# A change to a kernel

A Trainium2 kernel in raw Bass. Each change is traced through the code before it is run; then its result is given, and at the end why.

## The inputs

From the reference program:

~~~python
kernel_name = 'mk_xattn_seq_d4_seqx_r8_e28e34'
~~~

The reference program's inputs, by name, type and shape:

~~~text
x: float32 [128, 64, 128]
ctx_1024: float32 [128, 64, 128]
L0_xattn_Wq: float32 [128, 128]
L0_xattn_bq: float32 [128]
L0_xattn_Wk: float32 [128, 128]
L0_xattn_bk: float32 [128]
L0_xattn_Wv: float32 [128, 128]
L0_xattn_bv: float32 [128]
L0_xattn_Wo: float32 [128, 128]
L0_xattn_bo: float32 [128]
L0_xattn_ln1_g: float32 [128]
L0_xattn_ln1_b: float32 [128]
L0_xattn_W1: float32 [128, 512]
L0_xattn_b1: float32 [512]
L0_xattn_W2: float32 [512, 128]
L0_xattn_b2: float32 [128]
L0_xattn_ln2_g: float32 [128]
L0_xattn_ln2_b: float32 [128]
L1_xattn_Wq: float32 [128, 128]
L1_xattn_bq: float32 [128]
L1_xattn_Wk: float32 [128, 128]
L1_xattn_bk: float32 [128]
L1_xattn_Wv: float32 [128, 128]
L1_xattn_bv: float32 [128]
L1_xattn_Wo: float32 [128, 128]
L1_xattn_bo: float32 [128]
L1_xattn_W1: float32 [128, 512]
L1_xattn_b1: float32 [512]
L1_xattn_W2: float32 [512, 128]
L1_xattn_b2: float32 [128]
L2_xattn_Wt: float32 [128, 128]
L2_xattn_bt: float32 [128]
L2_xattn_Wv: float32 [128, 128]
L2_xattn_bv: float32 [128]
L2_xattn_Wg: float32 [128, 256]
L2_xattn_bg: float32 [128]
L2_xattn_gamma: float32 [128]
L2_xattn_beta: float32 [128]
L3_xattn_wq: float32 [128, 1024]
L3_xattn_wk: float32 [128, 1024]
L3_xattn_wv: float32 [128, 1024]
L3_xattn_wo: float32 [1024, 128]
L3_xattn_norm_w: float32 [128]
~~~

## The kernel

This version passes the check below. Parts that the changes do not touch are left out, as marked.

~~~python
from contextlib import ExitStack
import concourse.bass as bass
from concourse import mybir
F32 = mybir.dt.float32
BF16 = mybir.dt.bfloat16
ALU = mybir.AluOpType
ACT = mybir.ActivationFunctionType
AX = mybir.AxisListType
P = 128
B, L = 128, 64
GB = 8
TOK = GB * L
CH = TOK // P
G = B // GB
FT = 4
PAIRS = 8
LN_EPS = 1e-5
RMS_EPS = 1e-6
SCALE8 = 8.0 ** -0.5
NBANK = 8
NSLOT = 4
NSLOT_T = 2
DEPTH = 4
VEC = {n: i for i, n in enumerate(
# ... lines 25 to 27 left out
SQ = ["Wq0", "Wk0", "Wv0", "Wo0", "Wq1", "Wk1", "Wv1", "Wo1", "WtT", "WvisT", "WgtT", "WgvT"]
WCOL = {n: i * P for i, n in enumerate(SQ)}
# ... lines 30 to 34 left out
WCOLS = _at
CCOL = {"ident": 0, "causal": 128, "m_sa": 192, "m_c": 196, "m_a": 200, "m_v": 202}
CCOLS = 202 + 128
def order(phase):
    chain = [("load",)]
    for l in range(2):
        chain += [("qk", l), ("v", l)] + [("att", l, s) for s in range(GB + DEPTH)]
        chain += [("attout", l)]
        if l == 0:
            chain += [("lnT", 0), ("lnF", 0)]
        chain += [("ffn", l)]
        if l == 0:
            chain += [("lnT", 1), ("lnF", 1)]
    tail = [("vis",), ("tp",), ("agree",), ("gate",), ("lnT", 2), ("lnF", 2)]
    kv = [("k3", p) for p in range(PAIRS)] + [("v3", b) for b in range(GB)]
    finish = [("q3", p) for p in range(PAIRS)] + [("att3", s) for s in range(GB + DEPTH)] + [("out3",)]
    if phase == "first":
        return chain + merge(tail, kv, [0, 2, 4, 4, 3, 3])
    if phase == "last":
        return finish
    return finish + chain + merge(tail, kv, [0, 2, 4, 4, 3, 3])
def merge(main, extra, counts):
    out, k = [], 0
    for step, n in zip(main, counts):
        out += [step] + extra[k:k + n]
        k += n
    assert k == len(extra) and len(counts) == len(main)
    return out
def tiles_of(step):
    kind = step[0]
    if kind == "load":
        return ["xT", "cT"]
    if kind == "qk":
        return [("q", step[1]), ("k", step[1])]
    if kind == "v":
        return [("v", step[1], 0), ("v", step[1], 1)]
    if kind == "att":
        _, l, s = step
        return ([("S", l, s)] if s < GB else []) + ([("PT", l, s - 3)] if 0 <= s - 3 < GB else []) \
            + ([("O", l, (s - DEPTH) // 4)] if s >= DEPTH and (s - DEPTH) % 4 == 0 else [])
    if kind == "attout":
        return [("o", step[1])]
    if kind in ("lnT", "lnF"):
        return [step]
    if kind == "ffn":
        return [("h", step[1], j) for j in range(FT)] + [("f", step[1])]
    if kind == "vis":
        return ["vis", "gv"]
    if kind == "tp":
        return ["tp"]
    if kind == "agree":
        return ["gp", "ag"]
    if kind == "gate":
        return []
    if kind in ("k3", "v3", "q3"):
        return [step]
    if kind == "att3":
        s = step[1]
        return ([("S3", s)] if s < GB else []) + ([("PT3", s - 3)] if 0 <= s - 3 < GB else []) \
            + ([("O3", s - DEPTH)] if s >= DEPTH else [])
    return ["y3"]
def read_by(tile):
    kind, rest = (tile, ()) if isinstance(tile, str) else (tile[0], tile[1:])
    if kind in ("S", "PT"):
        return {"S": "exp_ready", "PT": "probT_ready"}[kind], GB * rest[0] + rest[1] + 1
    if kind in ("q", "k"):
        return {"q": "qm_ready", "k": "km_ready"}[kind], rest[0] + 1
    if kind in ("v", "O"):
        return {"v": "vm_ready", "O": "ctx_half"}[kind], 2 * rest[0] + rest[1] + 1
    if kind in ("o", "f"):
        return "f_ready", 2 * rest[0] + (1 if kind == "o" else 2)
    if kind == "h":
        return "h_ready", FT * rest[0] + rest[1] + 1
    if kind == "lnT":
        return "z_ready", rest[0] + 1
    if kind == "lnF":
        return ("ln_out", rest[0] + 1) if rest[0] < 2 else ("ynT_ready", 1)
    if kind in ("k3", "v3", "q3", "S3", "PT3", "O3"):
        name = {"S3": "exp3_ready", "PT3": "prob3T_ready", "O3": "ctx3_ready"}.get(kind, kind + "_ready")
        return name, rest[0] + 1
    return {"xT": "xT_ready", "cT": "cT_ready", "vis": "vis_ready", "gv": "gv_ready", "tp": "tp_ready",
            "gp": "gate_b", "ag": "centred", "y3": "out_ready"}[kind], 1
FINISH_TILES = ("q3", "S3", "PT3", "O3", "y3")
def is_finish(tile):
    return (tile if isinstance(tile, str) else tile[0]) in FINISH_TILES
class Signal:
    def __init__(self, sem, per_group):
        self.sem, self.per_group = sem, per_group
    def __call__(self, group, n):
        return self.sem, group * self.per_group + n
class Turn:
    TILES = {ph: [t for s in order(ph) for t in tiles_of(s)] for ph in ("first", "body", "last")}
    def __init__(self, phase, j=0):
        self.phase, self.j = phase, j
        self.chain = {"first": 0, "body": j + 1, "last": None}[phase]
        self.finish = {"first": None, "body": j, "last": G - 1}[phase]
        self.at = {t: i for i, t in enumerate(self.TILES[phase])}
        self.before = {"first": lambda b: 0,
                       "body": lambda b: self.uses("first", b) + j * self.uses("body", b),
                       "last": lambda b: self.uses("first", b) + (G - 1) * self.uses("body", b)}[phase]
    def on_bank(self, phase, b):
        tiles = self.TILES[phase]
        return [t for i, t in enumerate(tiles) if (i - len(tiles)) % NBANK == b]
    def fillings(self, phase, b):
        return [t for t in self.on_bank(phase, b) if t[0] != "O"]
    def uses(self, phase, b):
        return len(self.fillings(phase, b))
    def bank(self, tile):
        return (self.at[tile] - len(self.TILES[self.phase])) % NBANK
    def filled(self, tile):
        b = self.bank(tile)
        return self.before(b) + self.fillings(self.phase, b).index(tile) + 1
    def previous(self, tile):
        b = self.bank(tile)
        tiles = self.on_bank(self.phase, b)
        i = tiles.index(tile)
        if i:
            old = tiles[i - 1]
            return old, self.finish if is_finish(old) else self.chain
        if self.phase == "first":
            return None, None
        old = self.on_bank("body", b)[-1]
        assert not is_finish(old) and old == self.on_bank("first", b)[-1]
        return old, self.finish
def xattn_sequence_kernel(nc, x, ctx_in, weights, vectors, gamma_rows, beta_rows, constants, out):
    with ExitStack() as stack:
        def sb(name, shape, dt=F32):
            return stack.enter_context(nc.sbuf_tensor(name, shape, dt))
        def sem(name):
            return stack.enter_context(nc.semaphore(name))
        wt = sb("wt", [P, WCOLS])
        vec = sb("vec", [P, len(VEC)])
        cst = sb("cst", [P, CCOLS])
        ident_b = sb("ident_b", [P, P], BF16)
        causal_b = sb("causal_b", [P, L], BF16)
        gamma = sb("gamma", [P, P])
        beta = sb("beta", [P, P])
# ... lines 172 to 174 left out
        half = sb("half", [P, CH])
        ln_eps = sb("ln_eps", [P, CH])
        rms_eps = sb("rms_eps", [P, CH])
        ident = cst[:, 0:P]
        def w(name, c0=0, n=P):
            return wt[:, WCOL[name] + c0:WCOL[name] + c0 + n]
        def v(name):
            return vec[:, VEC[name]:VEC[name] + 1]
        def c(name, k=0, n=1):
            return cst[:, CCOL[name] + k:CCOL[name] + k + n]
        x_in = sb("x_in", [P, CH, P])
        c_in = sb("c_in", [P, CH, P])
        y_out = sb("y_out", [P, CH, P])
# ... lines 188 to 205 left out
        vis = sb("vis", [P, GB])
# ... lines 207 to 213 left out
        gate = sb("gate", [P, TOK])
# ... lines 215 to 217 left out
        msum = sb("msum", [P, CH])
        ms_eps = sb("ms_eps", [P, CH])
        rms = sb("rms", [P, CH])
        Q3 = sb("Q3", [P, PAIRS, GB, L])
        K3 = sb("K3", [P, PAIRS, GB, 2, L])
        V3 = sb("V3", [P, GB, PAIRS, 2, L])
        psum = [stack.enter_context(nc.psum_tensor(f"bank{i}", [P, 512], F32)) for i in range(NBANK)]
        bank_filled = [sem(f"bank_filled{i}") for i in range(NBANK)]
        signals = {}
        def signal(name, per_group):
            signals[name] = Signal(sem(name), per_group)
            return signals[name]
        x_loaded = signal("x_loaded", 32)
        out_stored = signal("out_stored", 16)
        out_ready = signal("out_ready", 1)
        xT_ready = signal("xT_ready", 1)
        cT_ready = signal("cT_ready", 1)
# ... lines 235 to 267 left out
        y_ready = signal("y_ready", 1)
        square_done = signal("square_done", 1)
        ms_ready = signal("ms_ready", 1)
        rms_ready = signal("rms_ready", 1)
        yn_ready = signal("yn_ready", 1)
# ... lines 273 to 276 left out
        ctx3_ready = signal("ctx3_ready", 8)
        class Softmax:
            def __init__(self, tag, per_group, scale):
                self.scale = scale
                self.prob = sb("prob" + tag, [P, NSLOT, 8, L])
                self.probT = sb("probT" + tag, [P, NSLOT_T, CH, P])
                self.negmax = sb("negmax" + tag, [P, NSLOT, 8], BF16)
                self.sums = sb("sums" + tag, [P, NSLOT, 8])
                self.rinv = sb("rinv" + tag, [P, NSLOT, 8])
                self.max_ready = signal(f"max{tag}_ready", per_group)
                self.shifted = signal(f"shifted{tag}", per_group)
                self.exp_ready = signal(f"exp{tag}_ready", per_group)
                self.sum_ready = signal(f"sum{tag}_ready", per_group)
                self.rinv_ready = signal(f"rinv{tag}_ready", per_group)
                self.norm_ready = signal(f"norm{tag}_ready", per_group)
                self.probT_ready = signal(f"prob{tag}T_ready", per_group)
        softmax01 = Softmax("", 2 * GB, SCALE8)
        softmax3 = Softmax("3", GB, 1.0)
        setup_loaded, setup_done = sem("setup_loaded"), sem("setup_done")
        def emptied(turn, tile):
            old, group = turn.previous(tile)
            if old is None:
                return None
            name, n = read_by(old)
            return signals[name](group, n)
        def filled(turn, tile):
            return bank_filled[turn.bank(tile)], turn.filled(tile)
        def run(eng, steps):
            for s in order("first"):
                steps(Turn("first"), s)
            with eng.Fori(0, G - 1) as j:
                turn = Turn("body", j)
                for s in order("body"):
                    steps(turn, s)
            for s in order("last"):
                steps(Turn("last"), s)
        block = stack.enter_context(nc.Block())
        @block.sync
        def _(sp):
            sp.dma_start(wt[:, :], weights).then_inc(setup_loaded, 16)
            for dst, src in ((vec, vectors), (cst, constants), (gamma, gamma_rows), (beta, beta_rows)):
                sp.dma_start(dst[:, :], src).then_inc(setup_loaded, 16)
            def load(group):
                rows = x[bass.ds(group * TOK, TOK), :].rearrange("(c p) f -> p c f", p=P)
                sp.dma_start(x_in[:, :, :], rows).then_inc(x_loaded.sem, 16)
                rows = ctx_in[bass.ds(group * TOK, TOK), :].rearrange("(c p) f -> p c f", p=P)
                sp.dma_start(c_in[:, :, :], rows).then_inc(x_loaded.sem, 16)
            def store(group):
                sp.wait_ge(*out_ready(group, 1))
                rows = out[bass.ds(group * TOK, TOK), :].rearrange("(c p) f -> p c f", p=P)
                sp.dma_start(rows, y_out[:, :, :]).then_inc(out_stored.sem, 16)
            load(0)
            sp.wait_ge(*xT_ready(0, 1))
            sp.wait_ge(*cT_ready(0, 1))
            load(1)
            with sp.Fori(0, G - 2) as j:
                store(j)
                sp.wait_ge(*xT_ready(j + 1, 1))
                sp.wait_ge(*cT_ready(j + 1, 1))
                load(j + 2)
            store(G - 2)
            store(G - 1)
            sp.wait_ge(out_stored.sem, 16 * G)
        @block.tensor
        def _(pe):
            pe.wait_ge(setup_loaded, 16 * 5)
            pe.wait_ge(setup_done, 2)
            def fill(turn, tile, last):
                last.then_inc(bank_filled[turn.bank(tile)], 1)
            def mm(o, lhsT, rhs, start=True, stop=True):
                return nc.tensor.matmul(o, lhsT, rhs, start=start, stop=stop, skip_group_check=True)
            def linear(turn, tile, wname, src, c0=0):
                if emptied(turn, tile):
                    pe.wait_ge(*emptied(turn, tile))
                o = psum[turn.bank(tile)]
                fill(turn, tile, mm(o[:, :], w(wname, c0), src))
            def transpose4(turn, tile, src):
                if emptied(turn, tile):
                    pe.wait_ge(*emptied(turn, tile))
                o = psum[turn.bank(tile)]
                for k in range(CH):
                    last = nc.tensor.transpose(o[:, k * P:(k + 1) * P], src(k), ident)
                fill(turn, tile, last)
            def attention(turn, g, s, sm, n0, S_, PT_, scores, values):
                if s < GB:
                    scores(s)
                if 0 <= s - 1 < GB:
                    b = s - 1
                    o = psum[turn.bank((*S_, b))]
                    pe.wait_ge(*sm.max_ready(g, n0 + b + 1))
                    mm(o[:, :], ident_b[:, :], sm.negmax[:, b % NSLOT, :].unsqueeze(2).broadcast_to([P, 8, L]),
                       start=False).then_inc(sm.shifted.sem, 1)
                if 0 <= s - 3 < GB:
                    b = s - 3
                    pe.wait_ge(*sm.norm_ready(g, n0 + b + 1))
                    pr = sm.prob[:, b % NSLOT].rearrange("p c k -> p (c k)")
                    transpose4(turn, (*PT_, b), lambda k: pr[:, k * P:(k + 1) * P])
                if s >= DEPTH:
                    b = s - DEPTH
                    pe.wait_ge(*sm.probT_ready(g, n0 + b + 1))
                    values(b)
            def steps(turn, step):
                kind, g = step[0], turn.chain
                if kind == "load":
                    pe.wait_ge(*x_loaded(g, 32))
# ... lines 382 to 392 left out
                elif kind == "v":
                    l = step[1]
                    for hf in range(2):
                        if emptied(turn, ("v", l, hf)):
                            pe.wait_ge(*emptied(turn, ("v", l, hf)))
                        o = psum[turn.bank(("v", l, hf))]
                        for i in range(4):
# ... lines 400 to 404 left out
                elif kind == "att":
                    l, s = step[1], step[2]
                    def scores(b):
                        if b == 0:
                            pe.wait_ge(*qm_ready(g, l + 1))
                            pe.wait_ge(*km_ready(g, l + 1))
                        tile = ("S", l, b)
                        if emptied(turn, tile):
                            pe.wait_ge(*emptied(turn, tile))
                        o = psum[turn.bank(tile)]
                        if l == 0:
                            mm(o[:, :], ident_b[:, :], causal_b[:, :].unsqueeze(1).broadcast_to([P, 8, L]),
                               stop=False)
                        for k in range(2):
                            last = mm(o[:, 256 * k:256 * (k + 1)],
                                      Qm[:, b, 2 * k:2 * k + 2, :].rearrange("p a q -> p (a q)"),
                                      Km[:, b, :, :].rearrange("p c k -> p (c k)"),
                                      start=(l == 1 and k == 0))
                        fill(turn, tile, last)
                    def values(b):
                        tile = ("O", l, b // 4)
                        if b == 0:
                            pe.wait_ge(*vm_ready(g, 2 * l + 2))
                        if b % 4 == 0 and emptied(turn, tile):
                            pe.wait_ge(*emptied(turn, tile))
                        o = psum[turn.bank(tile)]
                        for t in range(4):
                            last = mm(o[32 * t:32 * t + 32, (b % 4) * P:(b % 4 + 1) * P],
                                      Vm[:, b, 32 * t:32 * t + 32], softmax01.probT[:, b % NSLOT_T, t, :])
                        last.then_inc(pv_done.sem, 1)
# ... lines 435 to 466 left out
                elif kind == "vis":
                    pe.wait_ge(*pooled_ready(g, 1))
                    if emptied(turn, "vis"):
                        pe.wait_ge(*emptied(turn, "vis"))
                    o = psum[turn.bank("vis")]
                    fill(turn, "vis", mm(o[:, 0:GB], w("WvisT"), pooled[:, :]))
                    pe.wait_ge(*vis_ready(g, 1))
                    if emptied(turn, "gv"):
                        pe.wait_ge(*emptied(turn, "gv"))
                    o = psum[turn.bank("gv")]
                    fill(turn, "gv", mm(o[:, 0:GB], w("WgvT"), vis[:, :]))
# ... lines 478 to 480 left out
                elif kind == "agree":
# ... lines 482 to 484 left out
                    if emptied(turn, "ag"):
                        pe.wait_ge(*emptied(turn, "ag"))
                    o = psum[turn.bank("ag")]
                    fill(turn, "ag", mm(o[:, :], ones[:, :], agree_in[:, :]))
                elif kind == "k3":
                    linear(turn, step, "wk3", cT[:, :], step[1] * P)
                elif kind == "v3":
                    b = step[1]
                    if emptied(turn, step):
                        pe.wait_ge(*emptied(turn, step))
                    o = psum[turn.bank(step)]
                    for c2 in range(2):
# ... lines 497 to 499 left out
                elif kind == "q3":
                    pe.wait_ge(*ynT_ready(turn.finish, 1))
                    linear(turn, step, "wq3", ynT[:, :], step[1] * P)
                elif kind == "att3":
                    g3, s = turn.finish, step[1]
                    def scores3(b):
                        if b == 0:
                            pe.wait_ge(*q3_ready(g3, PAIRS))
                            pe.wait_ge(*k3_ready(g3, PAIRS))
                            pe.wait_ge(*v3_ready(g3, GB))
                        tile = ("S3", b)
                        if emptied(turn, tile):
                            pe.wait_ge(*emptied(turn, tile))
                        o = psum[turn.bank(tile)]
                        for t in range(4):
# ... lines 515 to 518 left out
                    def values3(b):
                        tile = ("O3", b)
                        if emptied(turn, tile):
                            pe.wait_ge(*emptied(turn, tile))
                        o = psum[turn.bank(tile)]
                        for t in (3, 2, 1, 0):
# ... lines 525 to 530 left out
                        fill(turn, tile, last)
                    attention(turn, g3, s, softmax3, 0, ("S3",), ("PT3",), scores3, values3)
                elif kind == "out3":
                    pe.wait_ge(*ctx3_ready(turn.finish, 8))
                    if emptied(turn, "y3"):
                        pe.wait_ge(*emptied(turn, "y3"))
                    o = psum[turn.bank("y3")]
                    for k in range(CH):
                        for p in range(PAIRS):
                            last = mm(o[:, k * P:(k + 1) * P],
                                      Q3[:, p, 2 * k:2 * k + 2, :].rearrange("p b q -> p (b q)"),
                                      w("wo3", p * P), start=(p == 0), stop=(p == PAIRS - 1))
                    fill(turn, "y3", last)
            run(pe, steps)
        @block.scalar
        def _(act):
            act.wait_ge(setup_loaded, 16 * 5)
            act.wait_ge(setup_done, 2)
            def steps(turn, step):
                kind, g = step[0], turn.chain
                if kind == "load":
                    act.wait_ge(*filled(turn, "xT"))
                    o = psum[turn.bank("xT")]
                    nc.scalar.activation(xT[:, :], o[:, :], ACT.Identity).then_inc(xT_ready.sem, 1)
                elif kind == "qk":
                    l = step[1]
                    tile = ("q", l)
                    act.wait_ge(*filled(turn, tile))
                    o = psum[turn.bank(tile)]
                    for k in range(4):
# ... lines 561 to 563 left out
                elif kind in ("att", "att3"):
# ... lines 565 to 567 left out
                    S_, PT_ = (("S3",), ("PT3",)) if three else (("S", step[1]), ("PT", step[1]))
                    if 0 <= s - 1 < GB:
                        b = s - 1
                        act.wait_ge(*sm.shifted(grp, n0 + b + 1))
                        o = psum[turn.bank((*S_, b))]
                        nc.scalar.activation(sm.prob[:, b % NSLOT].rearrange("p c k -> p (c k)"), o[:, :], ACT.Exp,
                                             scale=sm.scale).then_inc(sm.exp_ready.sem, 1)
                    if 0 <= s - 3 < GB:
                        b = s - 3
                        tile = (*PT_, b)
                        act.wait_ge(*filled(turn, tile))
                        if not three and n0 + b >= NSLOT_T:
                            act.wait_ge(*pv_done(grp, n0 + b + 1 - NSLOT_T))
                        o = psum[turn.bank(tile)]
                        nc.scalar.activation(sm.probT[:, b % NSLOT_T].rearrange("p t q -> p (t q)"), o[:, :],
                                             ACT.Identity).then_inc(sm.probT_ready.sem, 1)
                    if three and s >= DEPTH:
                        b = s - DEPTH
                        tile = ("O3", b)
                        act.wait_ge(*filled(turn, tile))
                        o = psum[turn.bank(tile)]
                        nc.scalar.activation(
                            Q3[:, :, b, :].rearrange("p (t a) q -> p a t q", a=2),
                            o[:, :].rearrange("p (a t q) -> p a t q", a=2, t=4), ACT.Identity
                        ).then_inc(ctx3_ready.sem, 1)
                elif kind == "lnF":
                    n = step[1]
                    act.wait_ge(*filled(turn, step))
                    o = psum[turn.bank(step)]
                    if n < 2:
# ... lines 598 to 600 left out
                    else:
                        nc.scalar.activation(ynT[:, :], o[:, :], ACT.Identity,
                                             scale=v("norm_w")).then_inc(ynT_ready.sem, 1)
                elif kind == "lnT" and step[1] == 2:
                    act.wait_ge(*y_ready(g, 1))
                    for k in range(CH):
                        last = nc.scalar.activation(sq[:, k, :], y[:, k, :], ACT.Square, scale=P ** -0.5,
                                                    accum_out=msum[:, k:k + 1])
                    last.then_inc(square_done.sem, 1)
                elif kind == "ffn":
                    l = step[1]
                    for j in range(FT):
                        tile = ("h", l, j)
                        act.wait_ge(*filled(turn, tile))
                        o = psum[turn.bank(tile)]
                        nc.scalar.activation(hT[:, j, :], o[:, :], ACT.Relu if l == 0 else ACT.Gelu_apprx_tanh,
                                             bias=v(f"b1_{l}_{j}")).then_inc(h_ready.sem, 1)
                elif kind == "tp":
                    act.wait_ge(*filled(turn, "tp"))
                    o = psum[turn.bank("tp")]
                    nc.scalar.activation(tpT[:, :], o[:, :], ACT.Identity, bias=v("bt")).then_inc(tp_ready.sem, 1)
                elif kind == "gate":
                    act.wait_ge(*centred(g, 1))
                    nc.scalar.activation(route[:, :], agree_in[:, :], ACT.Exp, scale=2.0)\
                        .then_inc(agree_exp.sem, 1)
                    act.wait_ge(*gate_b(g, 1))
                    nc.scalar.activation(gate[:, :], tpT[:, :], ACT.Tanh, bias=bg_half[:, 0:1], scale=0.5)\
                        .then_inc(gate_ready.sem, 1)
                elif kind == "q3":
                    p = step[1]
                    act.wait_ge(*filled(turn, step))
                    o = psum[turn.bank(step)]
                    last = nc.scalar.activation(Q3[:, p].rearrange("p b q -> p (b q)"), o[:, :], ACT.Identity)
                    last.then_inc(q3_ready.sem, 1)
                elif kind == "v3":
                    b = step[1]
                    act.wait_ge(*filled(turn, step))
                    o = psum[turn.bank(step)]
                    for c2 in range(2):
# ... lines 640 to 645 left out
        def _(pool):
            pool.memset(V3[:, :, :, :, :], 0.0)
            pool.memset(half[:, :], -0.5)
            pool.memset(ln_eps[:, :], LN_EPS)
            pool.memset(rms_eps[:, :], RMS_EPS)
            pool.memset(ones[:, :], 1.0).then_inc(setup_done, 1)
            pool.wait_ge(setup_done, 2)
            def steps(turn, step):
                kind, g = step[0], turn.chain
                if kind in ("att", "att3"):
                    three = kind == "att3"
                    s = step[-1]
                    sm, grp, n0 = (softmax3, turn.finish, 0) if three else (softmax01, g, GB * step[1])
                    if 0 <= s - 2 < GB:
                        b = s - 2
                        pool.wait_ge(*sm.rinv_ready(grp, n0 + b + 1))
                        pr = sm.prob[:, b % NSLOT]
                        ri = sm.rinv[:, b % NSLOT, :].unsqueeze(2).broadcast_to([P, 8, L])
                        nc.gpsimd.tensor_tensor(pr, pr, ri, ALU.mult).then_inc(sm.norm_ready.sem, 1)
                elif kind == "lnT":
                    n = step[1]
                    pool.wait_ge(*mv_ready(g, n + 1))
                    nc.gpsimd.tensor_tensor(var_eps[:, :], mv[:, :, 1], ln_eps[:, :], ALU.add)\
                        .then_inc(var_ready.sem, 1)
                    pool.wait_ge(*var_ready(g, n + 1))
                    nc.gpsimd.tensor_tensor(rstd[:, :], var_eps[:, :], half[:, :], ALU.pow)\
                        .then_inc(rstd_ready.sem, 1)
                    if n == 2:
                        pool.wait_ge(*square_done(g, 1))
                        nc.gpsimd.tensor_tensor(ms_eps[:, :], msum[:, :], rms_eps[:, :], ALU.add)\
                            .then_inc(ms_ready.sem, 1)
                        pool.wait_ge(*ms_ready(g, 1))
                        nc.gpsimd.tensor_tensor(rms[:, :], ms_eps[:, :], half[:, :], ALU.pow)\
                            .then_inc(rms_ready.sem, 1)
            run(pool, steps)
        @block.vector
        def _(dve):
            dve.memset(K3[:, :, :, :, :], 0.0)
            dve.wait_ge(setup_loaded, 16 * 5)
            dve.tensor_copy(ident_b[:, :], ident)
            dve.tensor_copy(causal_b[:, :], c("causal", 0, L))
            for l in range(2):
                dve.tensor_scalar(bqm[:, l, :], c("m_sa", 0, 4), v(f"bq{l}"), None, ALU.mult)
            dve.tensor_scalar(bg_half[:, :], v("bg"), 0.5, None, ALU.mult).then_inc(setup_done, 1)
            dve.wait_ge(setup_done, 2)
            def seqs(ap):
                return ap.rearrange("p (b q) -> p b q", b=GB)
            def over_tokens(ap):
                return ap[:, :].unsqueeze(2).broadcast_to([P, GB, L])
            def steps(turn, step):
# ... lines 696 to 717 left out
                elif kind in ("att", "att3"):
# ... lines 719 to 721 left out
                    if s < GB:
                        b = s
                        tile = ("S3", b) if three else ("S", step[1], b)
                        dve.wait_ge(*filled(turn, tile))
                        o = psum[turn.bank(tile)]
                        nc.vector.tensor_reduce(sm.negmax[:, b % NSLOT, :], o[:, :].rearrange("p (c k) -> p c k", c=8),
                                                AX.X, ALU.max, negate=True).then_inc(sm.max_ready.sem, 1)
                    if 0 <= s - 1 < GB:
                        b = s - 1
                        dve.wait_ge(*sm.exp_ready(grp, n0 + b + 1))
                        nc.vector.tensor_reduce(sm.sums[:, b % NSLOT, :], sm.prob[:, b % NSLOT], AX.X, ALU.add)\
                            .then_inc(sm.sum_ready.sem, 1)
                        dve.wait_ge(*sm.sum_ready(grp, n0 + b + 1))
                        if n0 + b >= NSLOT:
                            dve.wait_ge(*sm.norm_ready(grp, n0 + b + 1 - NSLOT))
                        nc.vector.reciprocal(sm.rinv[:, b % NSLOT, :], sm.sums[:, b % NSLOT, :])\
                            .then_inc(sm.rinv_ready.sem, 1)
                    if not three and s >= DEPTH and (s - DEPTH) % 4 == 3:
                        l, hf = step[1], (s - DEPTH) // 4
# ... lines 741 to 748 left out
                elif kind == "attout":
# ... lines 750 to 755 left out
                    nc.vector.scalar_tensor_tensor(fT[:, :], o[:, :], v(f"bo{l}"), (xT if l == 0 else x2T)[:, :],
                                                   ALU.add, ALU.add).then_inc(f_ready.sem, 1)
                elif kind == "lnT":
                    n = step[1]
# ... lines 760 to 766 left out
                    for k in range(CH):
                        last = nc.vector.bn_aggr(mv[:, k, :], stats[:, k, :])
                    last.then_inc(mv_ready.sem, 1)
                    dve.wait_ge(*mv_ready(g, n + 1))
                    dve.wait_ge(*rstd_ready(g, n + 1))
                    for k in range(CH):
                        last = nc.vector.tensor_scalar(z[:, k, :], o[:, k * P:(k + 1) * P], mv[:, k, 0:1],
                                                       rstd[:, k:k + 1], ALU.subtract, ALU.mult)
                    last.then_inc(z_ready.sem, 1)
                    if n == 2:
                        dve.wait_ge(*z_ready(g, 3))
                        nc.vector.tensor_tensor(y[:, :, :], z[:, :, :],
                                                gamma[:, :].unsqueeze(1).broadcast_to([P, CH, P]), ALU.mult)\
                            .then_inc(y_a.sem, 1)
                        dve.wait_ge(*y_a(g, 1))
                        nc.vector.tensor_tensor(y[:, :, :], y[:, :, :],
                                                beta[:, :].unsqueeze(1).broadcast_to([P, CH, P]), ALU.add)\
                            .then_inc(y_ready.sem, 1)
                        dve.wait_ge(*y_ready(g, 1))
                        dve.wait_ge(*rms_ready(g, 1))
                        for k in range(CH):
                            last = nc.vector.tensor_scalar(z[:, k, :], y[:, k, :], rms[:, k:k + 1], None, ALU.mult)
                        last.then_inc(yn_ready.sem, 1)
                elif kind == "ffn":
                    l = step[1]
                    dve.wait_ge(*filled(turn, ("f", l)))
# ... lines 793 to 799 left out
                elif kind == "vis":
                    dve.wait_ge(*cT_ready(g, 1))
                    nc.vector.tensor_reduce(pooled[:, :], seqs(cT[:, :]), AX.X, ALU.add)\
                        .then_inc(pooled_ready.sem, 1)
                    dve.wait_ge(*filled(turn, "vis"))
                    o = psum[turn.bank("vis")]
                    nc.vector.tensor_scalar(vis[:, :], o[:, 0:GB], 1.0 / L, v("bvis"), ALU.mult, ALU.add)\
# ... lines 807 to 812 left out
                    dve.wait_ge(*vis_ready(g, 1))
                    nc.vector.tensor_tensor(seqs(agree_in[:, :]), seqs(tpT[:, :]), over_tokens(vis), ALU.mult)\
                        .then_inc(agree_in_ready.sem, 1)
                elif kind == "gate":
                    dve.wait_ge(*filled(turn, "ag"))
                    o = psum[turn.bank("ag")]
                    nc.vector.tensor_reduce(amax[:, :], seqs(o[:, :]), AX.X, ALU.max).then_inc(amax_ready.sem, 1)
                    dve.wait_ge(*amax_ready(g, 1))
                    nc.vector.tensor_tensor(seqs(agree_in[:, :]), seqs(o[:, :]), over_tokens(amax), ALU.subtract)\
                        .then_inc(centred.sem, 1)
                    dve.wait_ge(*agree_exp(g, 1))
                    nc.vector.tensor_reduce(asum[:, :], seqs(route[:, :]), AX.X, ALU.add).then_inc(asum_ready.sem, 1)
                    dve.wait_ge(*asum_ready(g, 1))
                    nc.vector.reciprocal(ainv[:, :], asum[:, :]).then_inc(ainv_ready.sem, 1)
# ... lines 827 to 834 left out
                    dve.wait_ge(*filled(turn, "gp"))
                    o = psum[turn.bank("gp")]
                    nc.vector.tensor_tensor(tpT[:, :], o[:, :], fT[:, :], ALU.add).then_inc(gate_b.sem, 1)
                    dve.wait_ge(*gate_ready(g, 1))
                    nc.vector.scalar_tensor_tensor(gate[:, :], gate[:, :], 1.0, route[:, :], ALU.add, ALU.mult)\
                        .then_inc(gate_c.sem, 1)
                    dve.wait_ge(*gate_c(g, 1))
# ... lines 842 to 851 left out
                        h = slice(64 * c2, 64 * c2 + 64)
                        last = nc.vector.tensor_copy(K3[h, p, :, c2, :], o[h, :].rearrange("d (b k) -> d b k", b=GB))
                    last.then_inc(k3_ready.sem, 1)
                elif kind == "out3":
                    dve.wait_ge(*filled(turn, "y3"))
                    o = psum[turn.bank("y3")]
                    dve.wait_ge(out_stored.sem, 16 * turn.finish)
                    nc.vector.tensor_tensor(y_out[:, :, :], o[:, :].rearrange("p (c f) -> p c f", c=CH),
                                            y[:, :, :], ALU.add).then_inc(out_ready.sem, 1)
            run(dve, steps)
def kernel(**inputs):
# ... lines 863 to 868 left out
    def rows_to_columns(m):
        n = m.shape[0] // P
        return m.reshape(n, P, m.shape[1]).transpose(1, 0, 2).reshape(P, -1)
# ... lines 872 to 884 left out
    vectors = np.ascontiguousarray(np.stack([vecs[n] for n in VEC], axis=1))
# ... lines 886 to 888 left out
    constants = np.zeros((P, CCOLS), np.float32)
# ... lines 890 to 904 left out
    args = [nc.dram_tensor("in_" + n, m.shape, mybir.dt.from_np(m.dtype), kind="ExternalInput").ap()
            for n, m in arrays.items()]
    args.append(nc.dram_tensor("out", (B * L, P), F32, kind="ExternalOutput").ap())
# ... lines 908 to 911 left out
~~~

## The check

Each version is built for the chip and then run in the instruction-level simulator with its race detector on. The run must end, and the outputs must be finite and agree with the reference within bounds. A version can fail by a data race, a semaphore race, a deadlock, NaN or inf, wrong values, a read of memory that it has not written, or a refusal by the build. The simulator fills memory that was never written with NaN and refuses most reads of bytes that still belong to an earlier tile.

## Change 1, to the kernel above

~~~diff
--- before.py
+++ after.py
@@ -38,28 +38,37 @@
 def order(phase):
     chain = [("load",)]
     for l in range(2):
-        chain += [("qk", l), ("v", l)] + [("att", l, s) for s in range(GB + DEPTH)]
-        chain += [("attout", l)]
+        chain += [("qk", l), ("v", l)] + [("att", l, s) for s in range(GB + DEPTH)] + [("attout", l)]
         if l == 0:
-            chain += [("lnT", 0), ("lnF", 0)]
+            chain += [("lnT", 0), ("lnZ", 0), ("lnF", 0)]
         chain += [("ffn", l)]
         if l == 0:
-            chain += [("lnT", 1), ("lnF", 1)]
-    tail = [("vis",), ("tp",), ("agree",), ("gate",), ("lnT", 2), ("lnF", 2)]
+            chain += [("lnT", 1), ("lnZ", 1), ("lnF", 1)]
+    chain += [("vis",), ("tp",), ("agree",), ("gate", 0), ("gate", 1), ("gate", 2),
+              ("lnT", 2), ("lnZ", 2), ("lnY",), ("lnF", 2)]
+    last = GB + DEPTH - 1
+    finish = [("q3", p) for p in range(PAIRS)] + [("att3", s) for s in range(GB + DEPTH)] \
+        + [("out3", k) for k in range(CH)]
+    finish_after = {("load",): 2, ("qk", 0): 2, ("v", 0): 2, ("att", 0, 0): 2, ("att", 0, last): 1,
+                    ("attout", 0): 1, ("lnT", 0): 1, ("lnZ", 0): 1, ("lnF", 0): 1, ("ffn", 0): 1,
+                    ("lnT", 1): 1, ("lnZ", 1): 1, ("lnF", 1): 1, ("qk", 1): 1, ("v", 1): 1,
+                    ("att", 1, last): 1, ("attout", 1): 2, ("ffn", 1): 2}
     kv = [("k3", p) for p in range(PAIRS)] + [("v3", b) for b in range(GB)]
-    finish = [("q3", p) for p in range(PAIRS)] + [("att3", s) for s in range(GB + DEPTH)] + [("out3",)]
-    if phase == "first":
-        return chain + merge(tail, kv, [0, 2, 4, 4, 3, 3])
+    kv_after = {("vis",): 1, ("tp",): 1, ("agree",): 2, ("gate", 0): 2, ("gate", 1): 2, ("gate", 2): 1,
+                ("lnT", 2): 2, ("lnZ", 2): 3, ("lnY",): 2}
     if phase == "last":
         return finish
-    return finish + chain + merge(tail, kv, [0, 2, 4, 4, 3, 3])
-def merge(main, extra, counts):
-    out, k = [], 0
-    for step, n in zip(main, counts):
-        out += [step] + extra[k:k + n]
-        k += n
-    assert k == len(extra) and len(counts) == len(main)
-    return out
+    weave(chain, kv, kv_after)
+    if phase == "body":
+        weave(chain, finish, finish_after)
+    return chain
+def weave(steps, fillers, after):
+    assert sum(after.values()) == len(fillers)
+    fillers = list(fillers)
+    for step, n in after.items():
+        i = steps.index(step) + 1
+        steps[i:i] = fillers[:n]
+        del fillers[:n]
 def tiles_of(step):
     kind = step[0]
     if kind == "load":
@@ -84,15 +93,17 @@
         return ["tp"]
     if kind == "agree":
         return ["gp", "ag"]
-    if kind == "gate":
+    if kind in ("gate", "lnZ", "lnY"):
         return []
+    if kind == "out3":
+        return ["y3"] if step[1] == 0 else []
     if kind in ("k3", "v3", "q3"):
         return [step]
     if kind == "att3":
         s = step[1]
         return ([("S3", s)] if s < GB else []) + ([("PT3", s - 3)] if 0 <= s - 3 < GB else []) \
             + ([("O3", s - DEPTH)] if s >= DEPTH else [])
-    return ["y3"]
+    raise KeyError(kind)
 def read_by(tile):
     kind, rest = (tile, ()) if isinstance(tile, str) else (tile[0], tile[1:])
     if kind in ("S", "PT"):
@@ -531,16 +542,17 @@
                         fill(turn, tile, last)
                     attention(turn, g3, s, softmax3, 0, ("S3",), ("PT3",), scores3, values3)
                 elif kind == "out3":
-                    pe.wait_ge(*ctx3_ready(turn.finish, 8))
-                    if emptied(turn, "y3"):
+                    k = step[1]
+                    if k == 0:
+                        pe.wait_ge(*ctx3_ready(turn.finish, GB))
                         pe.wait_ge(*emptied(turn, "y3"))
                     o = psum[turn.bank("y3")]
-                    for k in range(CH):
-                        for p in range(PAIRS):
-                            last = mm(o[:, k * P:(k + 1) * P],
-                                      Q3[:, p, 2 * k:2 * k + 2, :].rearrange("p b q -> p (b q)"),
-                                      w("wo3", p * P), start=(p == 0), stop=(p == PAIRS - 1))
-                    fill(turn, "y3", last)
+                    for p in range(PAIRS):
+                        last = mm(o[:, k * P:(k + 1) * P],
+                                  Q3[:, p, 2 * k:2 * k + 2, :].rearrange("p b q -> p (b q)"),
+                                  w("wo3", p * P), start=(p == 0), stop=(p == PAIRS - 1))
+                    if k == CH - 1:
+                        fill(turn, "y3", last)
             run(pe, steps)
         @block.scalar
         def _(act):
@@ -601,7 +613,7 @@
                     else:
                         nc.scalar.activation(ynT[:, :], o[:, :], ACT.Identity,
                                              scale=v("norm_w")).then_inc(ynT_ready.sem, 1)
-                elif kind == "lnT" and step[1] == 2:
+                elif kind == "lnZ" and step[1] == 2:
                     act.wait_ge(*y_ready(g, 1))
                     for k in range(CH):
                         last = nc.scalar.activation(sq[:, k, :], y[:, k, :], ACT.Square, scale=P ** -0.5,
@@ -619,10 +631,11 @@
                     act.wait_ge(*filled(turn, "tp"))
                     o = psum[turn.bank("tp")]
                     nc.scalar.activation(tpT[:, :], o[:, :], ACT.Identity, bias=v("bt")).then_inc(tp_ready.sem, 1)
-                elif kind == "gate":
+                elif kind == "gate" and step[1] == 0:
                     act.wait_ge(*centred(g, 1))
                     nc.scalar.activation(route[:, :], agree_in[:, :], ACT.Exp, scale=2.0)\
                         .then_inc(agree_exp.sem, 1)
+                elif kind == "gate" and step[1] == 1:
                     act.wait_ge(*gate_b(g, 1))
                     nc.scalar.activation(gate[:, :], tpT[:, :], ACT.Tanh, bias=bg_half[:, 0:1], scale=0.5)\
                         .then_inc(gate_ready.sem, 1)
@@ -670,13 +683,13 @@
                     pool.wait_ge(*var_ready(g, n + 1))
                     nc.gpsimd.tensor_tensor(rstd[:, :], var_eps[:, :], half[:, :], ALU.pow)\
                         .then_inc(rstd_ready.sem, 1)
-                    if n == 2:
-                        pool.wait_ge(*square_done(g, 1))
-                        nc.gpsimd.tensor_tensor(ms_eps[:, :], msum[:, :], rms_eps[:, :], ALU.add)\
-                            .then_inc(ms_ready.sem, 1)
-                        pool.wait_ge(*ms_ready(g, 1))
-                        nc.gpsimd.tensor_tensor(rms[:, :], ms_eps[:, :], half[:, :], ALU.pow)\
-                            .then_inc(rms_ready.sem, 1)
+                elif kind == "lnY":
+                    pool.wait_ge(*square_done(g, 1))
+                    nc.gpsimd.tensor_tensor(ms_eps[:, :], msum[:, :], rms_eps[:, :], ALU.add)\
+                        .then_inc(ms_ready.sem, 1)
+                    pool.wait_ge(*ms_ready(g, 1))
+                    nc.gpsimd.tensor_tensor(rms[:, :], ms_eps[:, :], half[:, :], ALU.pow)\
+                        .then_inc(rms_ready.sem, 1)
             run(pool, steps)
         @block.vector
         def _(dve):
@@ -767,8 +780,11 @@
                     for k in range(CH):
                         last = nc.vector.bn_aggr(mv[:, k, :], stats[:, k, :])
                     last.then_inc(mv_ready.sem, 1)
+                elif kind == "lnZ":
+                    n = step[1]
                     dve.wait_ge(*mv_ready(g, n + 1))
                     dve.wait_ge(*rstd_ready(g, n + 1))
+                    o = psum[turn.bank(("lnT", n))]
                     for k in range(CH):
                         last = nc.vector.tensor_scalar(z[:, k, :], o[:, k * P:(k + 1) * P], mv[:, k, 0:1],
                                                        rstd[:, k:k + 1], ALU.subtract, ALU.mult)
@@ -782,11 +798,12 @@
                         nc.vector.tensor_tensor(y[:, :, :], y[:, :, :],
                                                 beta[:, :].unsqueeze(1).broadcast_to([P, CH, P]), ALU.add)\
                             .then_inc(y_ready.sem, 1)
-                        dve.wait_ge(*y_ready(g, 1))
-                        dve.wait_ge(*rms_ready(g, 1))
-                        for k in range(CH):
-                            last = nc.vector.tensor_scalar(z[:, k, :], y[:, k, :], rms[:, k:k + 1], None, ALU.mult)
-                        last.then_inc(yn_ready.sem, 1)
+                elif kind == "lnY":
+                    dve.wait_ge(*y_ready(g, 1))
+                    dve.wait_ge(*rms_ready(g, 1))
+                    for k in range(CH):
+                        last = nc.vector.tensor_scalar(z[:, k, :], y[:, k, :], rms[:, k:k + 1], None, ALU.mult)
+                    last.then_inc(yn_ready.sem, 1)
                 elif kind == "ffn":
                     l = step[1]
                     dve.wait_ge(*filled(turn, ("f", l)))
@@ -813,13 +830,14 @@
                     dve.wait_ge(*vis_ready(g, 1))
                     nc.vector.tensor_tensor(seqs(agree_in[:, :]), seqs(tpT[:, :]), over_tokens(vis), ALU.mult)\
                         .then_inc(agree_in_ready.sem, 1)
-                elif kind == "gate":
+                elif kind == "gate" and step[1] == 0:
                     dve.wait_ge(*filled(turn, "ag"))
                     o = psum[turn.bank("ag")]
                     nc.vector.tensor_reduce(amax[:, :], seqs(o[:, :]), AX.X, ALU.max).then_inc(amax_ready.sem, 1)
                     dve.wait_ge(*amax_ready(g, 1))
                     nc.vector.tensor_tensor(seqs(agree_in[:, :]), seqs(o[:, :]), over_tokens(amax), ALU.subtract)\
                         .then_inc(centred.sem, 1)
+                elif kind == "gate" and step[1] == 1:
                     dve.wait_ge(*agree_exp(g, 1))
                     nc.vector.tensor_reduce(asum[:, :], seqs(route[:, :]), AX.X, ALU.add).then_inc(asum_ready.sem, 1)
                     dve.wait_ge(*asum_ready(g, 1))
@@ -835,6 +853,7 @@
                     dve.wait_ge(*filled(turn, "gp"))
                     o = psum[turn.bank("gp")]
                     nc.vector.tensor_tensor(tpT[:, :], o[:, :], fT[:, :], ALU.add).then_inc(gate_b.sem, 1)
+                elif kind == "gate" and step[1] == 2:
                     dve.wait_ge(*gate_ready(g, 1))
                     nc.vector.scalar_tensor_tensor(gate[:, :], gate[:, :], 1.0, route[:, :], ALU.add, ALU.mult)\
                         .then_inc(gate_c.sem, 1)
@@ -852,7 +871,7 @@
                         h = slice(64 * c2, 64 * c2 + 64)
                         last = nc.vector.tensor_copy(K3[h, p, :, c2, :], o[h, :].rearrange("d (b k) -> d b k", b=GB))
                     last.then_inc(k3_ready.sem, 1)
-                elif kind == "out3":
+                elif kind == "out3" and step[1] == CH - 1:
                     dve.wait_ge(*filled(turn, "y3"))
                     o = psum[turn.bank("y3")]
                     dve.wait_ge(out_stored.sem, 16 * turn.finish)
~~~

### Trace

1. Inventory in diff order.
 - `order`: adds steps `("lnZ", n)`, `("lnY",)`, `("gate", 0..2)`, `("out3", 0..3)`; spreads `finish` of group j and `kv` through the chain of group j+1.
 - `weave` replaces `merge`.
 - `tiles_of`: no tiles for `gate`, `lnZ`, `lnY`; `y3` only at `("out3", 0)`.
 - PE `out3`: one k per step, `bank_filled` raised at k = 3.
 - ACT: square sum moves to `lnZ` 2 (`sq`, `msum`); gate split into Exp (0) and Tanh (1).
 - Pool: `rms` chain moves to `lnY`.
 - DVE: `z`, `y` in `lnZ`; final `z` in `lnY`; gate in three parts; `out3` add at k = 3.

2. Filler counts. `finish` has 8 + 12 + 4 = 24 steps. `finish_after` gives 2+2+2+2 = 8, then 1 each after `("att",0,last)`, `attout` 0, `lnT` 0, `lnZ` 0, `lnF` 0, `ffn` 0 (6), `lnT` 1, `lnZ` 1, `lnF` 1, `qk` 1, `v` 1 (5), `("att",1,last)` (1), then 2 + 2. The sum is 24. `kv` has 16, and 1+1+2+2+2+1+2+3+2 = 16. The assert in `weave` holds. In the body the eight `q3` go after `load`, `qk` 0, `v` 0 and `("att",0,0)`; the twelve `att3` follow in the next twelve places; `out3` 0, 1 follow `attout` 1 and 2, 3 follow `ffn` 1.

3. Does the assert in `Turn.previous` still hold? From `vis` on, "first" and "body" share vis, gv, tp, gp, ag, sixteen kv tiles, lnT 2 and lnF 2, which is 23 tiles. Every finish tile lies earlier. The last eight agree, and `old` belongs to chain group j, equal to `self.finish` of the next turn. The assert passes.

4. The `load` of group j+1 now directly follows the tail of group j. Could `cT` be overwritten while `v3` still reads it? The overwrite needs the new `cT` tile, which PE transposes after its `v3` matmuls; the Trainium skill (TensorE) states that MATMULs start and complete in program order. For `xT`, ACT waits on `filled(turn, "xT")`, and PE got there past `lnF` 2, whose input comes from DVE's `lnY`, long after DVE read `xT`. The printed waits cover both.

5. `y3` stays open over several steps. Its tile is at i; h, 1, 0..3 are i+1..i+4; f is i+5; vis and gv are i+6, i+7; `("k3",0)` is i+8. No tile enters its bank before `out3` 3. Each k uses `start=(p == 0)` after the earlier k is finished, so the clearing of bits that the PSUM page of the Trainium skill describes loses no open sum. `y` is read by DVE in `out3` 3, ahead of its `lnZ` 2 rewrite in DVE order. This closes on the tile distance.

6. Gate and norm splits. ACT gate 0 waits `centred`, raised in DVE gate 0; DVE gate 1 waits `agree_exp`; ACT gate 1 waits `gate_b`, raised in DVE gate 1; DVE gate 2 waits `gate_ready`. In `lnZ` 2 DVE raises `y_ready`, ACT squares and raises `square_done`, Pool `lnY` raises `rms_ready`, DVE `lnY` waits it. Each wait follows its producer in step order. Lines 827 to 834 are left out and are not judged. The name `o` in `lnZ` is set again by `o = psum[turn.bank(("lnT", n))]`.

7. Now the twelve `att3` steps lie far apart. A score tile `("S3", b)` is filled at step b, but its shift matmul, which gates its exponential, is issued at step b+1. In `attention` the order is:
 `if s < GB: scores(s)` first, then `if 0 <= s - 1 < GB:` with the `sm.negmax` matmul raising `shifted`.
 So at step s, `scores3(s)` runs its `emptied` wait before the shift of b = s-1 is issued. Question: can `("S3", s)` land in the bank of `("S3", s-1)`? That needs a multiple of eight tiles between the two starts.

8. Distances in the body.
 - `att3` 0 to 1: S3 0, then o 0: distance 2.
 - 1 to 2: S3 1, lnT 0: 2.
 - 2 to 3: S3 2; `lnZ` 0 has no tile: 1.
 - 3 to 4: S3 3, PT3 0, lnF 0: 3.
 - 4 to 5: `att3` 4 follows `lnF` 0 and `att3` 5 follows `ffn` 0. Tiles of `att3` 4: ("S3",4) at p, ("PT3",1) at p+1, ("O3",0) at p+2, since `s >= DEPTH` holds at 4. Tiles of `("ffn",0)`: ("h",0,0..3) at p+3..p+6 and ("f",0) at p+7. Then ("S3",5) is at p+8.
 Since `bank` is position mod `NBANK` = 8, S3 5 shares the bank of S3 4, and `on_bank` lists them as neighbours.

9. Waits with numbers, body turn j. `scores3(5)` executes `pe.wait_ge(*emptied(turn, tile))`. `previous` returns ("S3",4) with group `self.finish` = j, as `is_finish` is true. `read_by` gives `"exp3_ready"`, 4 + 1, and the signal has `per_group` GB, so PE waits for `exp3_ready` >= 8j + 5. Exponentials b = 0..3 bring it to 8j + 4. The fifth is ACT's work in step `att3` 5, at b = 4, after `act.wait_ge(*sm.shifted(grp, n0 + b + 1))`, which is `shifted3` >= 8j + 5. That increment comes only from the shift matmul for b = 4, which PE issues after `scores(5)` returns. PE stands in front of it.

10. Does anything else raise either semaphore? `shifted` is raised only in `attention`, `exp_ready` only by ACT's Exp. The omitted lines 515 to 518 follow the printed wait and cannot move it. PE waits on ACT, and ACT waits on a later PE instruction: a cycle on every schedule, first met in body j = 0. The old order had S3 5 only three tiles after S3 4, since the `att3` steps ran back to back.

11. Remaining gaps, briefly. 5 to 6: S3 5, PT3 2, O3 1, lnT 1: 4. 6 to 7: S3 6, PT3 3, O3 2: 3. Only the gap over `ffn` 0 is eight. SP's `store(j)` before `load(j + 2)` needs `out_ready` of the same body and closes no cycle of its own.

12. Weighing. The printed synchronisation of the splits shows no race or wrong value, and the "first" phase has no `att3`. The cycle at `("S3",5)` is certain in the first body turn, and no printed line reaches a failure earlier. The forecast is a deadlock: PE on `exp3_ready` = 5 and ACT on `shifted3` = 5 at j = 0.

Verdict before the run: it deadlocks (chance of passing: 3 in 100).

### Result

The version deadlocked.

~~~text
DeadlockException: Deadlock detected!
simulate(): machine quiescent with 43 timeline(s) still parked — deadlock:
  core 0 I-2016: parked on SemWait { wait: SyncWait { sync_type: semaphore, id: 164, ant_name: Some("shifted3"), wait_mode: sem_ge_reg, wait_value: None, wait_reg: Some("Activation_tmp_2013") }, receive_overhead_ns: 8 }
  core 0 I-2399: parked on SemWait { wait: SyncWait { sync_type: semaphore, id: 123, ant_name: Some("mv_ready"), wait_mode: sem_ge_reg, wait_value: None, wait_reg: Some("Pool_tmp_2396") }, receive_overhead_ns: 35 }
  core 0 I-2958: parked on SemWait { wait: SyncWait { sync_type: semaphore, id: 102, ant_name: Some("bank_filled2"), wait_mode: sem_ge_reg, wait_value: None, wait_reg: Some("DVE_tmp_2955") }, receive_overhead_ns: 7 }
  core 0 I-3310: parked on SemWait { wait: SyncWait { sync_type: semaphore, id: 110, ant_name: Some("out_ready"), wait_mode: sem_ge_reg, wait_value: None, wait_reg: Some("SP_tmp_68") }, receive_overhead_ns: 0 }
  core 0 I-947: parked on SemWait { wait: SyncWait { sync_type: semaphore, id: 165, ant_name: Some("exp3_ready"), wait_mode: sem_ge_reg, wait_value: None, wait_reg: Some("PE_tmp_579") }, receive_overhead_ns: 29 }
[cut]
~~~

## Trying a fix

Steps 8 and 9 found it: Activation is parked on `shifted3`, PE on `exp3_ready`, and DVE's `bank_filled2` fits `("S3", 5)`, position 48 of 118. The repair must bring that distance below eight; placing `ffn` 0 between `att3` 3 and 4 keeps the matmul order.

~~~diff
--- before.py
+++ after.py
@@ -50,8 +50,8 @@
     finish = [("q3", p) for p in range(PAIRS)] + [("att3", s) for s in range(GB + DEPTH)] \
         + [("out3", k) for k in range(CH)]
-    finish_after = {("load",): 2, ("qk", 0): 2, ("v", 0): 2, ("att", 0, 0): 2, ("att", 0, last): 1,
+    finish_after = {("load",): 2, ("qk", 0): 2, ("v", 0): 2, ("att", 0, 0): 2,
                     ("attout", 0): 1, ("lnT", 0): 1, ("lnZ", 0): 1, ("lnF", 0): 1, ("ffn", 0): 1,
                     ("lnT", 1): 1, ("lnZ", 1): 1, ("lnF", 1): 1, ("qk", 1): 1, ("v", 1): 1,
-                    ("att", 1, last): 1, ("attout", 1): 2, ("ffn", 1): 2}
+                    ("att", 1, last): 2, ("attout", 1): 2, ("ffn", 1): 2}
     kv = [("k3", p) for p in range(PAIRS)] + [("v3", b) for b in range(GB)]
     kv_after = {("vis",): 1, ("tp",): 1, ("agree",): 2, ("gate", 0): 2, ("gate", 1): 2, ("gate", 2): 1,
~~~

The counts still sum to 24. Across `ffn` 0 lie S3 3, PT3 0 and five `ffn` tiles, so S3 4 comes at distance seven; every other score gap is four or less. `y3` stays eight tiles before `("k3", 0)`, and the last eight tiles are unchanged. `att3` 9 and 10 now stand around layer 1's attention, where no score tile is open. The left-out lines could hide a race behind the deadlock, a modest risk. Chance of passing: 88 in 100.

The patched version passed the check.

The pass confirms that regrouping the steps removes the cycle; the patched version was not run on a chip. "The repair must bring that distance below eight" is too strong: issuing the shift matmul before `scores(s)` would also break it. "Keeps the matmul order" holds inside `attention` alone, since `att3` 0 to 10 each move one place later, `att3` 10 past all of layer 1's attention. The place after `("att",0,last)` loses its filler; `attention` itself still deadlocks at distance eight.

## Why change 1 failed

The deciding rule comes from the code: a wait must not precede, on its own engine, the instruction that its increment depends on. In the first kernel the `att3` steps ran back to back, S3 5 three tiles after S3 4, so that the banks differed.

A chip would hang too (not run): the skill's hang page lists unsatisfiable semaphore waits as a cause, and matmuls stay in program order.

The trace in hindsight. The forecast was right, and steps 7 to 10 decided it. Recounted, these hold: 24 and 16 fillers, 23 tail tiles, gaps 2, 2, 1, 3, 8, 4, 3, and y3 to `("k3",0)` eight. The value 8j + 5 follows from the code; the message prints only registers, so j = 0 rests on the code, where PE cannot get past the cycle in the first body turn.

Step 4 leans partly on left-out lines (the `v3` matmuls, the `cT` copy and PE's `lnF` step), so its "The printed waits cover both" claims too much, and step 6 leaves part of gate 1 unjudged. The deadlock did not settle these for later turns. The patched version keeps the split gate and norm steps and the new place of `load`, and its pass bears them out in the simulator.

To carry over. When steps of a software pipeline are spread among other work over rotating PSUM banks, recount the tiles between successive fillings; where a bank repeats, check that the wait for its emptying does not stand, on the same engine, before the instruction that the emptying needs.
